# A change to a kernel

A Trainium2 kernel in raw Bass. Each change is traced through the code before it is run; then its result is given, and at the end why.

## The inputs

From the reference program:

~~~python
kernel_name = 'mk_xattn_ffn_d2_seqx_r4_5df01b'
~~~

The reference program's inputs, by name, type and shape:

~~~text
x: float32 [2, 1024, 256]
ctx_1024: float32 [2, 154, 256]
mask_SxS2_fk1: float32 [1024, 154]
L0_xattn_Wq: float32 [256, 256]
L0_xattn_bq: float32 [256]
L0_xattn_Wk: float32 [256, 256]
L0_xattn_bk: float32 [256]
L0_xattn_Wv: float32 [256, 256]
L0_xattn_bv: float32 [256]
L0_ffn_w_router: float32 [16, 256]
L0_ffn_gate_up_proj: float32 [16, 256, 1024]
L0_ffn_down_proj: float32 [16, 512, 256]
L0_ffn_w_gate: float32 [512, 256]
L0_ffn_w_up: float32 [512, 256]
L0_ffn_w_down: float32 [256, 512]
L1_xattn_fm_w: float32 [16, 16]
L1_xattn_fm_b: float32 [16]
L1_xattn_fc_w: float32 [256, 512]
L1_xattn_fc_b: float32 [256]
L1_ffn_centroids: float32 [64, 256]
L1_ffn_expert_biases: float32 [64]
L1_ffn_Ws_up: float32 [256, 128]
L1_ffn_Ws_down: float32 [128, 256]
L1_ffn_W_up: float32 [64, 256, 128]
L1_ffn_W_down: float32 [64, 128, 256]
~~~

## The kernel

This version passes the check below. Parts that the changes do not touch are left out, as marked.

~~~python
import math
from contextlib import ExitStack
import concourse.bass as bass
from concourse import mybir
F32 = mybir.dt.float32
F16 = mybir.dt.float16
I32 = mybir.dt.int32
U32 = mybir.dt.uint32
ALU = mybir.AluOpType
ACT = mybir.ActivationFunctionType
X_AXIS = mybir.AxisListType.X
P = 128
BANK = 512
LN_EPS = 1e-5
MASKED = -1000000000.0
def build(nc, x, ctxT, mask, WqT, bq, Wk, bk, Wv, bv, w_routerT, gate_up, down, w_gateT, w_upT, w_downT,
          fm_wT, fm_b, fc_wT, fc_b, centroidsT, expert_biases, Ws_up, Ws_down, W_up, W_down, out):
    TOK, D = x.shape
    NB, _, S2 = ctxT.shape
    NT = TOK // P
    TPB = NT // NB
    KC = D // P
    SL = S2 - P
    QS = float(D) ** -0.5
# ... lines 25 to 29 left out
    HD = fm_b.shape[0]
    NH = D // HD
    FD = 2 * HD
    HG = P // FD
    NG = NH // HG
    VW = FD + 1
# ... lines 36 to 38 left out
    RING = 8
    GROUPS0, GROUPS1 = NX0 // RING, NX1 // RING
    scaled0 = nc.dram_tensor("scaled0", [TOK, D], F32).ap()
    routed0 = nc.dram_tensor("routed0", [NX0 * P, D], F32).ap()
    normed1 = nc.dram_tensor("normed1", [TOK, D], F32).ap()
    routed1 = nc.dram_tensor("routed1", [NX1 * P, D], F32).ap()
    ctx = ExitStack()
    with ctx:
        def sb(name, shape, dt=F32):
            return ctx.enter_context(nc.sbuf_tensor(name, shape, dt))
        sems = {}
        STEPS = {}
        for shared, names in (
# ... lines 52 to 62 left out
            ("norm3_steps", ("x2", "stats3", "mv3", "var3", "xn3", "x2b")),
            ("norm4_steps", ("x3", "stats4", "mv4", "var4", "xn4")),
            ("router1_steps", ("hs1", "biased", "best1", "rep1", "sel1")),
            ("weights1_steps", ("w_exp1", "w_sig", "w_sel", "w_sum", "w_sume", "w_inv", "weight")),
# ... lines 67 to 72 left out
        def S(name):
            name = STEPS[name][0] if name in STEPS else name
            if name not in sems:
                sems[name] = ctx.enter_context(nc.semaphore(name))
            return sems[name]
        def nth(name, n):
            if name not in STEPS:
                return n
            _, step, steps = STEPS[name]
            return n * steps + (step - steps)
        def some(n):
            return not (isinstance(n, int) and n <= 0)
        X = sb("X", [P, NT, D])
# ... lines 86 to 134 left out
        R = sb("R", [P, E1 * KC * P + E1 * D])
        Q = sb("Q", [P, 11204])
# ... lines 137 to 153 left out
        WB = 4
# ... lines 155 to 177 left out
        NUP = E1 * KC * F1
        w_up1 = R[:, 0:NUP].rearrange("p (e c f) -> p e c f", e=E1, c=KC)
        w_dn1 = R[:, NUP:NUP + E1 * D].rearrange("p (e d) -> p e d", e=E1)
        LATE = 24
# ... lines 182 to 203 left out
        PS = ctx.enter_context(nc.psum_tensor("PS", [P, 8, BANK], F32))
        def bank(b):
            return PS[:, b, :]
# ... lines 207 to 209 left out
        def chunks(a):
            return a.rearrange("(c p) n -> p c n", p=P)
        def tile_loop(eng, body):
            body(0)
            with eng.Fori(1, NT - 1, 1) as t:
                body(t)
            body(NT - 1)
        def group_loop(eng, groups, body):
            body(0)
            with eng.Fori(1, groups - 1, 1) as n:
                body(n)
            body(groups - 1)
        def row(ap, t):
            return ap[:, bass.ts(t, 1), :].rearrange("p a d -> p (a d)")
        @block.sync
        def _(sp):
# ... lines 226 to 245 left out
            def store0(t):
                sp.wait_ge(S("xs0"), nth("xs0", t + 1))
                sp.dma_start(scaled0[bass.ts(t, P), :], xs0).then_inc(S("xs0_stored"), 16)
# ... lines 249 to 260 left out
            def out0(n, k):
                sp.wait_ge(S("y0"), n * RING + k + 1)
                sp.dma_start(routed0[bass.ts(n * RING + k, P), :], y0[:, k]).then_inc(S(f"rows_out{k}"), 16)
            def experts0(n):
                for k in range(RING):
                    load0(n, k)
                    if k >= WB:
                        out0(n, k - WB)
                    elif not (isinstance(n, int) and n == 0):
                        out0(n - 1, k + RING - WB)
# ... lines 271 to 277 left out
            EB = 8
            def store1(t):
                sp.wait_ge(S("xn4"), nth("xn4", t + 1))
                sp.dma_start(normed1[bass.ts(t, P), :], xn4).then_inc(S("xn4_stored"), 16)
# ... lines 282 to 294 left out
            def experts1(n):
                for k in range(RING):
                    sp.wait_ge(S("y1"), n * RING + k + 1)
                    sp.dma_start(routed1[bass.ts(n * RING + k, P), :], y1[:, k]).then_inc(S(f"rows_out{k}"), 16)
            group_loop(sp, GROUPS1, experts1)
            def store_out(t):
                sp.wait_ge(S("final"), t + 1)
                sp.dma_start(out_t[bass.ts(t, 1)].rearrange("a p d -> (a p) d"), row(X, t)).then_inc(S("out_stored"), 16)
# ... lines 303 to 313 left out
        def scalar_makes(k, L):
            return L == 1 and k % 2 == 1
        def route_table(pe, one_lo, one_hi, NX, pairs, L):
            def pair4(i, first, last):
                for k in range(4):
                    if scalar_makes(k, L):
                        pe.wait_ge(S("scalar_lo"), 2 * i + k // 2 + 1)
                    pe.wait_ge(S("one_hi"), NT * L + 4 * i + k + 1)
                    pe.matmul(bank(4)[:, 0:NX], one_lo[:, k, :], one_hi[:, k, 0:NX],
                              start=first and k == 0, stop=last and k == 3).then_inc(S("pair"), 1)
# ... lines 324 to 381 left out
                def tile8(t):
                    pair4(2 * t, t)
                    pair4(2 * t + 1, t)
# ... lines 385 to 391 left out
        def _(pe):
# ... lines 393 to 417 left out
            def xn1_T(u):
                pe.wait_ge(S("xn1"), u + 1)
                if some(u):
                    pe.wait_ge(S("xn1T"), nth("xn1T", u))
                for c in range(KC):
                    i = pe.transpose(bank(0)[:, c * P:(c + 1) * P], xn1[:, c * P:(c + 1) * P], ident[:, :])
                i.then_inc(S("xn1T_ps"), 1)
            def scores0(u, b):
                pe.wait_ge(S("xn1T"), nth("xn1T", u + 1))
                if some(u):
                    pe.wait_ge(S("s0"), nth("s0", u))
                for c in range(KC):
                    pe.matmul(bank(1)[:, 0:S2], xn1T[:, c, :], qk[:, b, c, :], start=(c == 0), stop=False)
                pe.matmul(bank(1)[:, 0:S2], ones_row[:, :], bqk[0:1, b, :], start=False, stop=True).then_inc(S("s0_ps"), 1)
            def probs0_T(u):
                pe.wait_ge(S("p0"), nth("p0", u + 1))
                if some(u):
                    pe.wait_ge(S("p0T"), nth("p0T", u))
                for c in range(2):
                    i = pe.transpose(bank(2)[:, c * P:(c + 1) * P], p0[:, c, :], ident[:, :])
                i.then_inc(S("p0T_ps"), 1)
            def attend0(u, b):
                pe.wait_ge(S("p0T"), nth("p0T", u + 1))
                if some(u):
                    pe.wait_ge(S("x1"), nth("x1", u))
                for c in range(2):
                    i = pe.matmul(bank(3)[:, 0:D], p0T[:, c, :], v0[:, b, c, :], start=(c == 0), stop=(c == 1))
                i.then_inc(S("attn0_ps"), 1)
            def xn2_T(u):
                pe.wait_ge(S("xn2"), nth("xn2", u + 1))
                if some(u):
                    pe.wait_ge(S("xn2T"), u)
                for c in range(KC):
                    i = pe.transpose(bank(4)[:, c * P:(c + 1) * P], xn2[:, c * P:(c + 1) * P], ident[:, :])
                i.then_inc(S("xn2T_ps"), 1)
            def logits0(t):
                pe.wait_ge(S("xn2T"), t + 1)
                for c in range(KC):
                    i = pe.matmul(bank(4)[:, D:D + E0], xn2T[:, c, :], wr[:, c, :], start=(c == 0), stop=(c == KC - 1))
                i.then_inc(S("lg0_ps"), 1)
            def hidden0(t, w, b, name):
                if some(t):
                    pe.wait_ge(S("h0"), nth("h0", t))
                for f in range(FC0):
                    for c in range(KC):
                        i = pe.matmul(bank(b)[:, f * P:(f + 1) * P], w[:, c, f * P:(f + 1) * P], xn2T[:, c, :], start=(c == 0), stop=(c == KC - 1))
                i.then_inc(S(name), 1)
# ... lines 465 to 594 left out
            pe.wait_ge(S("small1_in"), 16 * 6)
            def xn3_T(u):
                pe.wait_ge(S("xn3"), nth("xn3", u + 1))
                for c in range(KC):
                    i = pe.transpose(bank(7)[:, c * P:(c + 1) * P], xn3[:, c * P:(c + 1) * P], ident[:, :])
                i.then_inc(S("xn3T_ps"), 1)
            def features(u):
                pe.wait_ge(S("xn3T"), u + 1)
                for g in range(NG):
                    i = pe.matmul(bank(7)[:, g * P:(g + 1) * P], fm2[:, g % 2, :], xn3T[:, g // 2, :], start=True, stop=True)
                i.then_inc(S("qf_ps"), 1)
            def scores1(t, g, b):
                s = 2 * (g % 2)
                pe.wait_ge(S("qf"), t + 1)
                if some(NG * t + g - 1):
                    pe.wait_ge(S("prob"), NG * t + g - 1)
                for h in range(HG):
                    i = pe.matmul(bank(s + h // 2)[:, (h % 2) * S2:(h % 2 + 1) * S2], qf[:, g, :], kbd[:, b, HG * g + h, :], start=True, stop=True)
                i.then_inc(S("s1_ps"), 1)
            def probs1_T(t, g):
                p = g % 2
                pe.wait_ge(S("prob"), NG * t + g + 1)
                if some(NG * t + g):
                    pe.wait_ge(S("probT"), NG * t + g)
                for h in range(HG):
                    i = pe.transpose(bank(4)[:, h * P:(h + 1) * P], prob[:, p].rearrange("p (k h) -> p h k", h=HG)[:, h, 0:P], ident[:, :])
                i.then_inc(S("probT_ps"), 1)
                if some(NG * t + g):
                    pe.wait_ge(S("leftT"), NG * t + g)
                pe.transpose(bank(5)[0:SL * HG, 0:P], prob[:, p, P * HG:S2 * HG], ident[:, :]).then_inc(S("leftT_ps"), 1)
            def attend1(t, g, b):
                p = g % 2
                pe.wait_ge(S("leftT"), NG * t + g + 1)
                pe.wait_ge(S("probT"), NG * t + g + 1)
                if g % 2 == 0:
                    if some((NG // 2) * t + g // 2):
                        pe.wait_ge(S("of"), (NG // 2) * t + g // 2)
                o = bank(6)[:, p * HG * VW:(p + 1) * HG * VW]
                pe.matmul(o, leftT[0:SL * HG, p, :], vl[0:SL * HG, b, HG * g:HG * (g + 1), :].rearrange("p h v -> p (h v)"), start=True, stop=True)
                for h in range(HG):
                    i = pe.matmul(o[:, h * VW:(h + 1) * VW], probT[:, p, h, :], vb[:, b, HG * g + h, :], start=False, stop=True, skip_group_check=True)
                i.then_inc(S("o_ps"), 1)
            def of_T(t):
                pe.wait_ge(S("of"), (NG // 2) * (t + 1))
                for g in range(NG):
                    i = pe.transpose(bank(7)[:, g * P:(g + 1) * P], of[:, HG * g:HG * (g + 1), :].rearrange("p h f -> p (h f)"), ident[:, :])
                i.then_inc(S("ofT_ps"), 1)
            def project(t):
                pe.wait_ge(S("ofT"), t + 1)
                for g in range(NG):
                    i = pe.matmul(bank(7)[:, 0:D], ofT[:, g, :], fcw[:, g, :], start=(g == 0), stop=(g == NG - 1))
                i.then_inc(S("fc_ps"), 1)
            def xn4_T(t):
                pe.wait_ge(S("xn4"), nth("xn4", t + 1))
                for c in range(KC):
                    i = pe.transpose(bank(7)[:, c * P:(c + 1) * P], xn4[:, c * P:(c + 1) * P], ident[:, :])
                i.then_inc(S("xn4T_ps"), 1)
            def logits1(t):
                pe.wait_ge(S("xn4T"), t + 1)
                for c in range(KC):
                    pe.matmul(bank(7)[:, 0:E1], xn4T[:, c, :], cen[:, c, :], start=(c == 0), stop=(c == KC - 1))
                for c in range(KC):
                    i = pe.matmul(bank(7)[:, E1:E1 + P], wsu[:, c, :], xn4T[:, c, :], start=(c == 0), stop=(c == KC - 1))
                i.then_inc(S("lg1_ps"), 1)
            def shared1(t):
                pe.wait_ge(S("sel1"), nth("sel1", t + 1))
                pe.wait_ge(S("aff"), t + 1)
                pe.matmul(bank(7)[:, 0:D], hs1T, wsd, start=True, stop=True).then_inc(S("ffn1_ps"), 1)
            def ranks1(t):
                if some(t):
                    pe.wait_ge(S("sel_sum1"), nth("sel_sum1", t))
                pe.matmul(bank(7)[:, D:D + E1], tri[:, :], row(sel, t), start=True, stop=False)
                pe.matmul(bank(7)[:, D:D + E1], ones16[:, :], sel_sum[:, :], start=False, stop=True).then_inc(S("rank1_ps"), 1)
            def back_end1(t):
                shared1(t)
                ranks1(t)
            def attention1(t, b, b_next, behind=2, coming=True):
                scores1(t, 2, b)
                scores1(t, 3, b)
                if behind >= 2:
                    back_end1(t - 2)
                attend1(t, 0, b)
                if behind >= 2:
                    pe.wait_ge(S("x3s"), t - 1)
                    pe.wait_ge(S("rank1"), nth("rank1", t - 1))
                if coming:
                    xn3_T(t + 1)
                probs1_T(t, 1)
                if coming:
                    features(t + 1)
                attend1(t, 1, b)
                if behind:
                    if coming:
                        pe.wait_ge(S("qf"), t + 2)
                    of_T(t - 1)
                probs1_T(t, 2)
                if coming:
                    scores1(t + 1, 0, b_next)
                if behind:
                    project(t - 1)
                attend1(t, 2, b)
                probs1_T(t, 3)
                if coming:
                    scores1(t + 1, 1, b_next)
                if behind:
                    xn4_T(t - 1)
                attend1(t, 3, b)
                if behind:
                    logits1(t - 1)
                if coming:
                    probs1_T(t + 1, 0)
            xn3_T(0)
            features(0)
            scores1(0, 0, 0)
            scores1(0, 1, 0)
            probs1_T(0, 0)
            attention1(0, 0, 0, behind=0)
            attention1(1, 0, 0, behind=1)
            attention1(2, 0, 0)
            with pe.Fori(3, TPB - 1, 1) as t:
                attention1(t, 0, 0)
            attention1(TPB - 1, 0, NB - 1)
            with pe.Fori(TPB, NT - 1, 1) as t:
                attention1(t, NB - 1, NB - 1)
            attention1(NT - 1, NB - 1, NB - 1, coming=False)
            t = NT - 1
            back_end1(t - 1)
            pe.wait_ge(S("x3s"), t)
            pe.wait_ge(S("rank1"), nth("rank1", t))
            of_T(t)
            project(t)
            xn4_T(t)
            logits1(t)
            back_end1(t)
            pe.wait_ge(S("rank1"), nth("rank1", NT))
            route_counts(pe, E1, NX1, 1)
            route_table(pe, one_lo1, one_hi1, NX1, NT * TOP1, 1)
            def x1_T(n, k):
                j = n * RING + k
                p = k % 2
                pe.wait_ge(S(f"rows_in{k}"), 16 * (n + 1 + GROUPS0))
                for c in range(KC):
                    i = pe.transpose(bank(p)[:, c * P:(c + 1) * P], g1[:, k, c * P:(c + 1) * P], ident[:, :])
                i.then_inc(S("x1T_ps"), 1)
            def experts(at, count):
                _, e = nc.values_load_multi_w_load_instructions(expert_of[0:1, bass.ds(at, count)], engines=(pe.engine,), min_val=0, max_val=E1 - 1,
                                                                    skip_runtime_bounds_check_because="the row counts experts and stops at the last")
                return e
            def up1(n, k, e):
                j = n * RING + k
                p = k % 2
                pe.wait_ge(S("x1T"), j + 1)
                for c in range(KC):
                    i = pe.matmul(bank(2 + p)[:, 0:F1], x1T[:, p, c, :], w_up1[:, bass.ts(e, 1), c, :], start=(c == 0), stop=(c == KC - 1))
                i.then_inc(S("up1_ps"), 1)
            def h1_T(n, k):
                j = n * RING + k
                p = k % 2
                pe.wait_ge(S("h1"), j + 1)
                pe.transpose(bank(4 + p)[:, 0:P], h1[:, p, :], ident[:, :]).then_inc(S("h1T_ps"), 1)
            def down1(n, k, e):
                j = n * RING + k
                p = k % 2
                pe.wait_ge(S("h1T"), j + 1)
                if some(j - 1):
                    pe.wait_ge(S("y1"), j - 1)
                pe.matmul(bank(6 + p)[:, 0:D], h1T[:, p, :], w_dn1[:, bass.ts(e, 1), :], start=True, stop=True).then_inc(S("dn1_ps"), 1)
            kept = [pe.alloc_register(f"kept{i}") for i in range(2)]
            def experts1(n):
                first, final = (isinstance(n, int) and n == at for at in (0, GROUPS1 - 1))
                e = [experts(n * RING, 1)[0]]
# ... lines 766 to 796 left out
        def _(act):
# ... lines 798 to 807 left out
            def xn1_T(u):
                act.wait_ge(S("xn1T_ps"), nth("xn1T_ps", u + 1))
                if some(u):
                    act.wait_ge(S("s0_ps"), nth("s0_ps", u))
                act.activation(xn1T.rearrange("p c n -> p (c n)"), bank(0)[:, 0:D], ACT.Copy).then_inc(S("xn1T"), 1)
            def probs0(u):
                act.wait_ge(S("nm0"), nth("nm0", u + 1))
                if some(u):
                    act.wait_ge(S("p0T_ps"), nth("p0T_ps", u))
                if some(u):
                    act.wait_ge(S("rinv0"), nth("rinv0", u))
                act.activation(p0.rearrange("p c n -> p (c n)")[:, 0:S2], s0, ACT.Exp, bias=nm0[:, :], accum_out=rsum[:, :]).then_inc(S("p0"), 1)
            def probs0_T(u):
                act.wait_ge(S("p0T_ps"), nth("p0T_ps", u + 1))
                if some(u):
                    act.wait_ge(S("attn0_ps"), nth("attn0_ps", u))
                act.activation(p0T.rearrange("p c n -> p (c n)"), bank(2)[:, 0:2 * P], ACT.Copy).then_inc(S("p0T"), 1)
            def xn2_T(u):
                act.wait_ge(S("xn2T_ps"), nth("xn2T_ps", u + 1))
                if some(u):
                    act.wait_ge(S("up0_ps"), nth("up0_ps", u))
                act.activation(xn2T.rearrange("p c n -> p (c n)"), bank(4)[:, 0:D], ACT.Copy).then_inc(S("xn2T"), 1)
            def score0(t):
                act.wait_ge(S("best0"), nth("best0", t + 1))
                if some(t):
                    act.wait_ge(S("score0"), nth("score0", t))
                act.activation(sg_e[:, 0:1], best[:, 0:1], ACT.Exp, scale=-1.0).then_inc(S("sg0"), 1)
            def gate0(t):
                act.wait_ge(S("gate0_ps"), nth("gate0_ps", t + 1))
                if some(t):
                    act.wait_ge(S("ha0"), nth("ha0", t))
                act.activation(th0, bank(5), ACT.Tanh, scale=0.5).then_inc(S("th0"), 1)
# ... lines 840 to 876 left out
                act.wait_ge(S("vl_ps"), b + 1)
                act.activation(vl[0:SL * HG, b, :, 0:FD], bank(1)[0:SL * HG, :].rearrange("p (h f) -> p h f", h=NH), ACT.Exp).then_inc(S("vl"), 1)
            def x0_T(n, k):
                j = n * RING + k
                act.wait_ge(S("x0T_ps"), j + 1)
                if some(j - 1):
                    act.wait_ge(S("eu0_ps"), j - 1)
                act.activation(x0T[:, k % 2].rearrange("p c n -> p (c n)"), bank(4 + k % 2)[:, 0:D], ACT.Copy).then_inc(S("x0T"), 1)
            def silu0(n, k):
                j = n * RING + k
                act.wait_ge(S("eg0_ps"), j + 1)
                if some(j - 1):
                    act.wait_ge(S("e0T"), j - 1)
                act.activation(sg0[:, k % 2], bank(k % 2), ACT.Silu).then_inc(S("sg0x"), 1)
            def experts0(n):
                for k in range(RING):
                    silu0(n, k)
                    if k + 1 < RING:
                        x0_T(n, k + 1)
                    elif not (isinstance(n, int) and n == GROUPS0 - 1):
                        x0_T(n + 1, 0)
            x0_T(0, 0)
            group_loop(act, GROUPS0, experts0)
            def xn3_T(u):
                act.wait_ge(S("xn3T_ps"), nth("xn3T_ps", u + 1))
                act.activation(xn3T.rearrange("p c n -> p (c n)"), bank(7)[:, 0:D], ACT.Copy).then_inc(S("xn3T"), 1)
            def features(u):
                act.wait_ge(S("qf_ps"), nth("qf_ps", u + 1))
                if some(u):
                    act.wait_ge(S("s1_ps"), NG * u)
                act.activation(qf.rearrange("p g n -> p (g n)"), bank(7), ACT.Exp, bias=fmc).then_inc(S("qf"), 1)
            def probs1(t, g):
                act.wait_ge(S("nmax"), NG * t + g + 1)
                if some(NG * t + g - 1):
                    act.wait_ge(S("leftT_ps"), NG * t + g - 1)
                for h in range(HG):
                    src = bank(2 * (g % 2) + h // 2)[:, (h % 2) * S2:(h % 2 + 1) * S2]
                    i = act.activation(prob[:, g % 2].rearrange("p (k h) -> p h k", h=HG)[:, h, :], src, ACT.Exp, bias=nmax2[:, g % 2, h:h + 1])
                i.then_inc(S("prob"), 1)
            def probs1_T(t, g):
                act.wait_ge(S("leftT_ps"), NG * t + g + 1)
                if some(NG * t + g - 1):
                    act.wait_ge(S("o_ps"), NG * t + g - 1)
                act.activation(leftT[0:SL * HG, g % 2], bank(5)[0:SL * HG, 0:P], ACT.Copy).then_inc(S("leftT"), 1)
            def xn4_T(t):
                act.wait_ge(S("xn4T_ps"), nth("xn4T_ps", t + 1))
                act.activation(xn4T.rearrange("p c n -> p (c n)"), bank(7)[:, 0:D], ACT.Copy).then_inc(S("xn4T"), 1)
            def of_T(t):
                act.wait_ge(S("ofT_ps"), nth("ofT_ps", t + 1))
                if some(t):
                    act.wait_ge(S("fc_ps"), nth("fc_ps", t))
                act.activation(ofT.rearrange("p g n -> p (g n)"), bank(7), ACT.Copy).then_inc(S("ofT"), 1)
            def logits1(t):
                act.wait_ge(S("lg1_ps"), nth("lg1_ps", t + 1))
                if some(t):
                    act.wait_ge(S("hs1"), nth("hs1", t))
                act.activation(th1, bank(7)[:, E1:E1 + P], ACT.Tanh, scale=0.5).then_inc(S("th1"), 1)
                act.activation(row(weight, t), bank(7)[:, 0:E1], ACT.Copy).then_inc(S("aff"), 1)
            def attention1(t, behind=True, coming=True):
                probs1(t, 2)
                if coming:
                    xn3_T(t + 1)
                probs1_T(t, 1)
                if coming:
                    features(t + 1)
                probs1(t, 3)
                if behind:
                    of_T(t - 1)
                probs1_T(t, 2)
                if coming:
                    probs1(t + 1, 0)
                probs1_T(t, 3)
                if behind:
                    xn4_T(t - 1)
                if coming:
                    probs1(t + 1, 1)
                if behind:
                    logits1(t - 1)
                if coming:
                    probs1_T(t + 1, 0)
            xn3_T(0)
            features(0)
            probs1(0, 0)
            probs1(0, 1)
            probs1_T(0, 0)
            attention1(0, behind=False)
            attention1(1)
            with act.Fori(2, NT - 1, 1) as t:
                attention1(t)
            attention1(NT - 1, coming=False)
            of_T(NT - 1)
            xn4_T(NT - 1)
            logits1(NT - 1)
            act.wait_ge(S("aff"), NT)
            act.activation(weight[:, :, :], weight[:, :, :], ACT.Exp, scale=-1.0).then_inc(S("w_exp"), 1)
            def one_lo2(i):
                for k in (1, 3):
                    m = 4 * i + k
                    act.wait_ge(S("pair"), NT + m - 3)
                    act.activation(away[:, k // 2, :], iota16[:, 0:P], ACT.Abs, scale=-1.0, bias=slot_lo[:, bass.ts(m, 1)]).then_inc(S("away"), 1)
                for k in (1, 3):
                    act.wait_ge(S("away"), 2 * i + k // 2 + 1)
                    act.activation(one_lo1[:, k, :], away[:, k // 2, :], ACT.Relu, scale=-1.0, bias=one_col[:, :]).then_inc(S("scalar_lo"), 1)
            act.wait_ge(S("lo"), nth("lo", 2))
            one_lo2(0)
            with act.Fori(1, NT * TOP1 // 4, 1) as i:
                one_lo2(i)
            def x1_T(n, k):
                j = n * RING + k
                act.wait_ge(S("x1T_ps"), j + 1)
                act.activation(x1T[:, k % 2].rearrange("p c n -> p (c n)"), bank(k % 2)[:, 0:D], ACT.Copy).then_inc(S("x1T"), 1)
            def silu1(n, k):
                j = n * RING + k
                act.wait_ge(S("up1_ps"), j + 1)
                if some(j - 1):
                    act.wait_ge(S("h1T_ps"), j - 1)
                act.activation(h1[:, k % 2, :], bank(2 + k % 2)[:, 0:F1], ACT.Silu).then_inc(S("h1"), 1)
            def experts1(n):
                for k in range(RING):
                    silu1(n, k)
                    if k + 2 < RING:
                        x1_T(n, k + 2)
                    elif not (isinstance(n, int) and n == GROUPS1 - 1):
                        x1_T(n + 1, k + 2 - RING)
            x1_T(0, 0)
            x1_T(0, 1)
            group_loop(act, GROUPS1, experts1)
        @block.vector
        def _(dve):
            dve.memset(ones16[:, :], 1.0).then_inc(S("dve_const"), 1)
            dve.memset(ones_row[:, :], 1.0).then_inc(S("dve_const"), 1)
            dve.memset(neg_half[:, :], -0.5).then_inc(S("neg_half"), 1)
            dve.memset(fm2, 0.0).then_inc(S("zeroed"), 1)
            dve.memset(p0, 0.0).then_inc(S("dve_const"), 1)
            dve.memset(v0[:, :, 1, :], 0.0).then_inc(S("dve_const"), 1)
            dve.memset(sel_sum[:, :], 0.0).then_inc(S("dve_const"), 1)
            dve.wait_ge(S("x_in"), 64)
            for t in range(NT):
                dve.bn_stats(weight[:, t, 0:6], X[:, t, :]).then_inc(S("stats1"), 1)
            for t in range(NT):
                dve.wait_ge(S("stats1"), t + 1)
                dve.bn_aggr(mv_all[:, t, :], weight[:, t, 0:6]).then_inc(S("mv1"), 1)
            dve.wait_ge(S("mv1"), NT)
            dve.tensor_scalar(rstd_all[:, :], mv_all[:, :, 1], LN_EPS, None, ALU.add).then_inc(S("var1"), 1)
            dve.wait_ge(S("dve_const"), 5)
# ... lines 1022 to 1034 left out
            def norm1(u):
                if some(u):
                    dve.wait_ge(S("xn1T_ps"), nth("xn1T_ps", u))
                dve.tensor_scalar(xn1, row(X, u), row(mv_all, u)[:, 0:1], rstd_all[:, bass.ts(u, 1)], ALU.subtract, ALU.mult).then_inc(S("xn1"), 1)
            def softmax0(u, m):
                dve.wait_ge(S("s0_ps"), nth("s0_ps", u + 1))
                if some(u):
                    dve.wait_ge(S("p0"), nth("p0", u))
                dve.scalar_tensor_tensor(s0, row(msk, m), MASKED, bank(1)[:, 0:S2], ALU.mult, ALU.add).then_inc(S("s0"), 1)
                dve.wait_ge(S("s0"), nth("s0", u + 1))
                dve.tensor_reduce(nm0[:, :], s0, X_AXIS, ALU.max, negate=True).then_inc(S("nm0"), 1)
# ... lines 1046 to 1061 left out
            def norm_apply(t, name, dst):
                dve.wait_ge(S("rstd" + name), t + 1)
                dve.tensor_scalar(dst, row(X, t), mv[:, 0:1], rstd[:, :], ALU.subtract, ALU.mult).then_inc(S("xn" + name), 1)
            def norm2(u):
                if some(u):
                    dve.wait_ge(S("xn2T_ps"), u)
                norm_apply(u, "2", xn2)
# ... lines 1069 to 1093 left out
            def ranks0(t):
                dve.wait_ge(S("rank0_ps"), nth("rank0_ps", t + 1))
                dve.tensor_copy(row(rank, t)[:, 0:E0], bank(7)[:, 0:E0]).then_inc(S("rank0"), 1)
                dve.tensor_tensor(sel_sum[:, 0:E0], sel_sum[:, 0:E0], row(sel, t)[:, 0:E0], ALU.add).then_inc(S("sel_sum0"), 1)
            def gated0(t):
                dve.wait_ge(S("th0"), nth("th0", t + 1))
                dve.scalar_tensor_tensor(a0, th0, 1.0, bank(5), ALU.add, ALU.mult).then_inc(S("ha0"), 1)
            def hidden0(t):
                dve.wait_ge(S("ha0"), nth("ha0", t + 1))
                dve.wait_ge(S("up0_ps"), nth("up0_ps", t + 1))
                if some(t):
                    dve.wait_ge(S("ffn0_ps"), nth("ffn0_ps", t))
                dve.scalar_tensor_tensor(h0.rearrange("p c n -> p (c n)"), a0, 0.5, bank(6), ALU.mult, ALU.mult).then_inc(S("h0"), 1)
            def shared0(t):
                dve.wait_ge(S("ffn0_ps"), nth("ffn0_ps", t + 1))
                dve.tensor_tensor(row(X, t), row(X, t), bank(7)[:, 0:D], ALU.add).then_inc(S("x1s"), 1)
# ... lines 1110 to 1169 left out
            def out_x0(n, k):
                j = n * RING + k
                dve.wait_ge(S("dn0"), j + 1)
                if some(16 * n):
                    dve.wait_ge(S(f"rows_out{k}"), 16 * n)
                dve.tensor_copy(y0[:, k], bank(6 + k % 2)[:, 0:D]).then_inc(S("y0"), 1)
# ... lines 1176 to 1183 left out
            out_x0(GROUPS0 - 1, RING - 1)
            def residual2(u):
                dve.wait_ge(S("yg"), 16 * (u + 1))
                dve.tensor_tensor(row(X, u), row(X, u), yg, ALU.add).then_inc(S("x2"), 1)
                dve.wait_ge(S("x2"), nth("x2", u + 1))
                dve.sem_inc(S("waited_dve"), 1)
                norm_stats(u, "3")
            def norm3(u):
                if some(u):
                    dve.wait_ge(S("xn3T_ps"), nth("xn3T_ps", u))
                norm_apply(u, "3", xn3)
                dve.wait_ge(S("xn3"), nth("xn3", u + 1))
                dve.tensor_tensor(row(X, u), row(X, u), fcb, ALU.add).then_inc(S("x2b"), 1)
            def softmax1(t, g):
                dve.wait_ge(S("s1_ps"), NG * t + g + 1)
                if some(NG * t + g - 1):
                    dve.wait_ge(S("prob"), NG * t + g - 1)
                src = PS[:, 2 * (g % 2):2 * (g % 2) + 2, 0:2 * S2].rearrange("p b (h k) -> p b h k", h=2)
                dve.tensor_reduce(nmax2[:, g % 2, :].rearrange("p (b h) -> p b h", b=2), src, X_AXIS, ALU.max, negate=True).then_inc(S("nmax"), 1)
            def probs1_T(t, g):
                dve.wait_ge(S("probT_ps"), NG * t + g + 1)
                if some(NG * t + g - 1):
                    dve.wait_ge(S("o_ps"), NG * t + g - 1)
                dve.tensor_copy(probT[:, g % 2].rearrange("p h n -> p (h n)"), bank(4)).then_inc(S("probT"), 1)
            def heads(t, g):
                half = g // 2
                dve.wait_ge(S("o_ps"), NG * t + g + 1)
                if some((NG // 2) * t + half):
                    dve.wait_ge(S("of"), (NG // 2) * t + half)
                o = bank(6)[:, 0:2 * HG * VW].rearrange("p (h v) -> p h v", v=VW)
                dve.reciprocal(den[:, :], o[:, :, FD]).then_inc(S("den"), 1)
                dve.wait_ge(S("den"), (NG // 2) * t + half + 1)
                if half == 0:
                    if some(t):
                        dve.wait_ge(S("ofT_ps"), nth("ofT_ps", t))
                dve.tensor_tensor(of[:, 2 * HG * half:2 * HG * (half + 1), :], o[:, :, 0:FD], den[:, :].unsqueeze(2).broadcast_to([P, 2 * HG, FD]), ALU.mult).then_inc(S("of"), 1)
            def residual3(t):
                dve.wait_ge(S("fc_ps"), nth("fc_ps", t + 1))
                dve.wait_ge(S("x2b"), nth("x2b", t + 1))
                dve.tensor_tensor(row(X, t), row(X, t), bank(7)[:, 0:D], ALU.add).then_inc(S("x3"), 1)
                dve.wait_ge(S("x3"), nth("x3", t + 1))
                dve.sem_inc(S("waited_dve"), 1)
                norm_stats(t, "4")
            def norm4(t):
                if some(t):
                    dve.wait_ge(S("xn4T_ps"), nth("xn4T_ps", t))
                    dve.wait_ge(S("xn4_stored"), t * 16)
                norm_apply(t, "4", xn4)
            def router1(t):
                dve.wait_ge(S("lg1_ps"), nth("lg1_ps", t + 1))
                dve.wait_ge(S("th1"), t + 1)
                dve.wait_ge(S("aff"), t + 1)
                if some(t):
                    dve.wait_ge(S("ffn1_ps"), nth("ffn1_ps", t))
                dve.scalar_tensor_tensor(hs1T, th1, 1.0, bank(7)[:, E1:E1 + P], ALU.add, ALU.mult).then_inc(S("hs1"), 1)
                if some(t):
                    dve.wait_ge(S("sel1"), nth("sel1", t))
                dve.tensor_tensor(lg2[:, :], bank(7)[:, 0:E1], ebb, ALU.add).then_inc(S("biased"), 1)
                dve.wait_ge(S("biased"), nth("biased", t + 1))
                dve.sem_inc(S("waited_dve"), 1)
                dve.max(best[:, :], lg2[:, :]).then_inc(S("best1"), 1)
                dve.wait_ge(S("best1"), nth("best1", t + 1))
                dve.sem_inc(S("waited_dve"), 1)
                dve.match_replace(small[:, :], best[:, :], lg2[:, :], -3.0e38).then_inc(S("rep1"), 1)
                dve.wait_ge(S("rep1"), nth("rep1", t + 1))
                dve.tensor_tensor(row(sel, t), small[:, :], lg2[:, :], ALU.not_equal).then_inc(S("sel1"), 1)
            def back_end1(t):
                dve.wait_ge(S("rank1_ps"), nth("rank1_ps", t + 1))
                dve.scalar_tensor_tensor(row(X, t), bank(7)[:, 0:D], 0.5, row(X, t), ALU.mult, ALU.add).then_inc(S("x3s"), 1)
                dve.tensor_copy(row(rank, t), bank(7)[:, D:D + E1]).then_inc(S("rank1"), 1)
                dve.tensor_tensor(sel_sum[:, :], sel_sum[:, :], row(sel, t), ALU.add).then_inc(S("sel_sum1"), 1)
            def attention1(t, behind=2, coming=2):
                softmax1(t, 2)
                if behind >= 2:
                    back_end1(t - 2)
                softmax1(t, 3)
                if coming >= 2:
                    residual2(t + 2)
                probs1_T(t, 1)
                if coming >= 2:
                    norm3(t + 2)
                heads(t, 1)
                probs1_T(t, 2)
                if coming >= 1:
                    softmax1(t + 1, 0)
                if behind:
                    residual3(t - 1)
                probs1_T(t, 3)
                if behind:
                    norm4(t - 1)
                if coming >= 1:
                    softmax1(t + 1, 1)
                heads(t, 3)
                if coming >= 1:
                    probs1_T(t + 1, 0)
                if behind:
                    router1(t - 1)
            dve.wait_ge(S("small1_in"), 16 * 6)
            dve.memset(sel_sum[:, :], 0.0).then_inc(S("sums_zeroed"), 1)
            dve.wait_ge(S("sums_zeroed"), 1)
            residual2(0)
            norm3(0)
            residual2(1)
            norm3(1)
            softmax1(0, 0)
            softmax1(0, 1)
            probs1_T(0, 0)
            attention1(0, behind=0)
            attention1(1, behind=1)
            attention1(2)
            with dve.Fori(3, NT - 2, 1) as t:
                attention1(t)
            attention1(NT - 2, coming=1)
            attention1(NT - 1, coming=0)
            t = NT - 1
            back_end1(t - 1)
            residual3(t)
            norm4(t)
            router1(t)
            back_end1(t)
            dve.wait_ge(S("sel_sum1"), nth("sel_sum1", NT))
            dve.wait_ge(S("x3s"), NT)
            dve.sem_inc(S("attention1_done"), 1)
            dve.wait_ge(S("xn4_stored"), 16 * NT)
            dve.sem_inc(S("sel_total"), 1)
            route_vector(dve, slot_key, one_lo1, one_hi1, E1, NX1, TOP1, 1)
            dve.wait_ge(S("w_exp"), 1)
            dve.tensor_scalar(weight[:, :, :], weight[:, :, :], 1.0, None, ALU.add).then_inc(S("w_exp1"), 1)
            dve.wait_ge(S("w_exp1"), nth("w_exp1", 1))
            dve.reciprocal(weight[:, :, :], weight[:, :, :]).then_inc(S("w_sig"), 1)
            dve.wait_ge(S("w_sig"), nth("w_sig", 1))
            dve.tensor_tensor(weight[:, :, :], weight[:, :, :], sel[:, :, :], ALU.mult).then_inc(S("w_sel"), 1)
            dve.wait_ge(S("w_sel"), nth("w_sel", 1))
            dve.tensor_reduce(rstd_all[:, :], weight[:, :, :], X_AXIS, ALU.add).then_inc(S("w_sum"), 1)
            dve.wait_ge(S("w_sum"), nth("w_sum", 1))
            dve.tensor_scalar(rstd_all[:, :], rstd_all[:, :], 1e-8, None, ALU.add).then_inc(S("w_sume"), 1)
            dve.wait_ge(S("w_sume"), nth("w_sume", 1))
            dve.reciprocal(rstd_all[:, :], rstd_all[:, :]).then_inc(S("w_inv"), 1)
            dve.wait_ge(S("w_inv"), nth("w_inv", 1))
            dve.tensor_tensor(weight[:, :, :], weight[:, :, :], rstd_all[:, :].unsqueeze(2).broadcast_to([P, NT, E1]), ALU.mult).then_inc(S("weight"), 1)
            dve.wait_ge(S("weight"), nth("weight", 1))
            def h1_T(n, k):
                j = n * RING + k
                p = k % 2
                dve.wait_ge(S("h1T_ps"), j + 1)
                if some(j - 1):
                    dve.wait_ge(S("dn1_ps"), j - 1)
                dve.tensor_copy(h1T[:, p, :], bank(4 + p)[:, 0:P]).then_inc(S("h1T"), 1)
            def out_x1(n, k):
                j = n * RING + k
                dve.wait_ge(S("dn1_ps"), j + 1)
                dve.wait_ge(S(f"rows_out{k}"), 16 * (n + GROUPS0))
                dve.tensor_copy(y1[:, k], bank(6 + k % 2)[:, 0:D]).then_inc(S("y1"), 1)
            def lag(step, n, k, d):
                k -= d
                if k >= 0:
                    step(n, k)
                elif not (isinstance(n, int) and n == 0):
                    step(n - 1, k + RING)
            def slot_weight(t, k):
                m = t * TOP1 + k
                if some(m - TOP1 + 1):
                    dve.wait_ge(S("w_slot"), m - TOP1 + 1)
                dve.scalar_tensor_tensor(slot_junk[:, k, :], row(slot_key, t), slots[:, bass.ts(m, 1)], row(weight, t), ALU.is_equal, ALU.mult,
                                         accum_out=w_slot[:, bass.ts(m, 1)]).then_inc(S("w_slot"), 1)
            def experts1(n, weights):
                for k in range(RING):
                    lag(h1_T, n, k, 1)
                    lag(out_x1, n, k, 2)
                    if weights:
                        slot_weight(n, k)
            experts1(0, True)
            with dve.Fori(1, NT, 1) as n:
                experts1(n, True)
            with dve.Fori(NT, GROUPS1, 1) as n:
                experts1(n, False)
# ... lines 1360 to 1380 left out
        def _(pool):
            pool.memset(ident[:, :], 0.0).then_inc(S("pool_const"), 1)
            pool.memset(tri[:, :], 0.0).then_inc(S("pool_const"), 1)
            pool.memset(triinc[:, :], 0.0).then_inc(S("pool_const"), 1)
            pool.memset(head_at, 0.0).then_inc(S("pool_const"), 1)
            pool.wait_ge(S("pool_const"), 4)
            pool.affine_select(out=head_at, in_=head_at, compare_op=ALU.not_equal, fill=1.0, base=0, pattern=[[-1, HG], [-HG, SL]], channel_multiplier=1).then_inc(S("pool_const"), 1)
            pool.affine_select(out=ident[:, :], in_=ident[:, :], compare_op=ALU.not_equal, fill=1.0, base=0, pattern=[[-1, P]], channel_multiplier=1).then_inc(S("pool_const"), 1)
            pool.affine_select(out=tri[:, :], in_=tri[:, :], compare_op=ALU.is_ge, fill=1.0, base=0, pattern=[[-1, P]], channel_multiplier=1).then_inc(S("pool_const"), 1)
            pool.affine_select(out=triinc[:, :], in_=triinc[:, :], compare_op=ALU.is_gt, fill=1.0, base=0, pattern=[[-1, P]], channel_multiplier=1).then_inc(S("pool_const"), 1)
            pool.iota(iota16[:, :], pattern=[[1, NX1]], base=0, channel_multiplier=0, allow_small_or_imprecise_dtypes=True).then_inc(S("pool_const"), 1)
            pool.iota(step128[:, :], pattern=[[P, NT]], base=0, channel_multiplier=0, allow_small_or_imprecise_dtypes=True).then_inc(S("pool_const"), 1)
            pool.iota(token_id[:, :], pattern=[[P, NT]], base=0, channel_multiplier=1, allow_small_or_imprecise_dtypes=True).then_inc(S("pool_const"), 1)
            pool.wait_ge(S("pool_const"), 11)
            pool.sem_inc(S("consts"), 1)
            pool.memset(one_col[:, :], 1.0).then_inc(S("log_scale"), 1)
            pool.memset(log_scale[:, :], math.log(QS)).then_inc(S("log_scale"), 1)
            pool.memset(vl[:, :, :, FD:VW], 1.0).then_inc(S("setup1_zeroed"), 1)
            pool.memset(vb[:, :, :, FD:VW], 1.0).then_inc(S("setup1_zeroed"), 1)
            pool.wait_ge(S("neg_half"), 1)
            pool.wait_ge(S("var1"), 1)
            pool.tensor_tensor(out=rstd_all[:, :], in0=rstd_all[:, :], in1=neg_half[:, :], op=ALU.pow).then_inc(S("rstd1"), 1)
            def power(name, t):
                pool.wait_ge(S("var" + name), nth("var" + name, t + 1))
                pool.tensor_tensor(out=rstd[:, :], in0=var_eps[:, :], in1=neg_half[:, 0:1], op=ALU.pow).then_inc(S("rstd" + name), 1)
            pool.memset(kbd, 0.0).then_inc(S("setup1_zeroed"), 1)
            power("2", 0)
            with pool.Fori(1, NT, 1) as t:
                power("2", t)
            def gathers(i, L, src, dst, before):
                for s in range(2):
                    n = i * 2 + s
                    for k in range(RING):
                        if some(n * 16 + 16 * (before - 1)):
                            pool.wait_ge(S(f"rows_in{k}"), n * 16 + 16 * (before - 1))
                    pool.tensor_copy(idx8[:, s, :], token_of[:, bass.ts(n, RING)]).then_inc(S(f"idx{L}"), 1)
                    pool.wait_ge(S(f"idx{L}"), n + 1)
                    for k in range(RING):
                        if some(n * RING + k - RING + 1):
                            pool.wait_ge(S(f"x{L}T_ps"), n * RING + k - RING + 1)
                        pool.sem_inc(S("waited_pool"), 1)
                        pool.indirect_dma_start(out=dst[:, k, :], out_offset=None, in_=src,
                                                in_offset=bass.IndirectOffsetOnAxis(ap=idx8[:, s, k:k + 1], axis=0)).then_inc(S(f"rows_in{k}"), 16)
            pool.wait_ge(S("table"), 1)
            pool.wait_ge(S("xs0_stored"), 16 * NT)
            gathers(0, 0, scaled0, g0, 0)
            with pool.Fori(1, GROUPS0 // 2, 1) as i:
                gathers(i, 0, scaled0, g0, 0)
            for k in range(RING):
                pool.wait_ge(S(f"rows_out{k}"), 16 * GROUPS0)
            def gather_y0(u):
                if some(u):
                    pool.wait_ge(S("x2"), nth("x2", u))
                pool.tensor_copy(idx1[:, :], slot_i[:, bass.ts(u, 1)]).then_inc(S("idx_y"), 1)
                pool.wait_ge(S("idx_y"), u + 1)
                pool.sem_inc(S("waited_pool"), 1)
                pool.indirect_dma_start(out=yg, out_offset=None, in_=routed0, in_offset=bass.IndirectOffsetOnAxis(ap=idx1[:, 0:1], axis=0)).then_inc(S("yg"), 16)
            gather_y0(0)
            power("3", 0)
            gather_y0(1)
            power("3", 1)
            gather_y0(2)
            def norms(t, behind=True, coming=True):
                if coming:
                    power("3", t + 2)
                    if not (isinstance(t, int) and t == NT - 3):
                        gather_y0(t + 3)
                if behind:
                    power("4", t - 1)
            norms(0, behind=False)
            norms(1)
            with pool.Fori(2, NT - 3, 1) as t:
                norms(t)
            for t in range(NT - 3, NT + 1):
                norms(t, coming=(t + 2 < NT))
            pool.wait_ge(S("table"), 2)
            gathers(0, 1, normed1, g1, GROUPS0)
            with pool.Fori(1, GROUPS1 // 2, 1) as i:
                gathers(i, 1, normed1, g1, GROUPS0)
            def combine(i):
                for half in range(2):
                    t = i * 2 + half
                    for k in range(TOP1):
                        if some(16 * (i + (1 - half) * (GROUPS0 + GROUPS1))):
                            pool.wait_ge(S(f"rows_in{RING * half + k}"), 16 * (i + (1 - half) * (GROUPS0 + GROUPS1)))
                    pool.tensor_copy(idx8[:, half, :], slot_i[:, bass.ts(t, TOP1)]).then_inc(S("idx_c"), 1)
                    pool.wait_ge(S("idx_c"), t + 1)
                    for k in range(TOP1):
                        if some(TOP1 * t + k - 2 * TOP1 + 1):
                            pool.wait_ge(S("acc"), TOP1 * t + k - 2 * TOP1 + 1)
                        pool.sem_inc(S("waited_pool"), 1)
                        pool.indirect_dma_start(out=cg[:, half, k, :], out_offset=None, in_=routed1,
                                                in_offset=bass.IndirectOffsetOnAxis(ap=idx8[:, half, k:k + 1], axis=0)).then_inc(S(f"rows_in{RING * half + k}"), 16)
            for k in range(RING):
                pool.wait_ge(S(f"rows_out{k}"), 16 * (GROUPS0 + GROUPS1))
            combine(0)
            with pool.Fori(1, NT // 2, 1) as i:
                combine(i)
_OUT = ((2, 1024, 256), "float32")
def _layout(inputs):
    import numpy as np
    a = {k: np.asarray(v) for k, v in inputs.items()}
    named = {
        "x": a["x"].reshape(-1, a["x"].shape[-1]),
        "ctxT": a["ctx_1024"].transpose(0, 2, 1),
        "mask": a["mask_SxS2_fk1"],
        "WqT": a["L0_xattn_Wq"].T, "bq": a["L0_xattn_bq"].reshape(-1, P).T,
        "Wk": a["L0_xattn_Wk"], "bk": a["L0_xattn_bk"].reshape(-1, P).T,
        "Wv": a["L0_xattn_Wv"], "bv": a["L0_xattn_bv"],
        "w_routerT": a["L0_ffn_w_router"].T,
        "gate_up": a["L0_ffn_gate_up_proj"], "down": a["L0_ffn_down_proj"],
        "w_gateT": a["L0_ffn_w_gate"].T, "w_upT": a["L0_ffn_w_up"].T, "w_downT": a["L0_ffn_w_down"].T,
        "fm_wT": a["L1_xattn_fm_w"].T, "fm_b": a["L1_xattn_fm_b"],
        "fc_wT": a["L1_xattn_fc_w"].T, "fc_b": a["L1_xattn_fc_b"],
        "centroidsT": a["L1_ffn_centroids"].T, "expert_biases": a["L1_ffn_expert_biases"],
        "Ws_up": a["L1_ffn_Ws_up"], "Ws_down": a["L1_ffn_Ws_down"],
        "W_up": a["L1_ffn_W_up"], "W_down": a["L1_ffn_W_down"],
    }
    return {k: np.ascontiguousarray(v) for k, v in named.items()}
def kernel(**inputs):
    import concourse.bacc as bacc
    from concourse.bass_utils import run_bass_kernel_spmd as run
    nc = bacc.Bacc("TRN2", target_bir_lowering=False, num_devices=1)
    arrays, args = {}, {}
    for name, a in _layout(inputs).items():
        arrays[f"in_{name}"] = a
        args[name] = nc.dram_tensor(f"in_{name}", a.shape, mybir.dt.from_np(a.dtype), kind="ExternalInput").ap()
    result = nc.dram_tensor("out_x", [_OUT[0][0] * _OUT[0][1], _OUT[0][2]], F32, kind="ExternalOutput").ap()
    build(nc, **args, out=result)
    r = run(nc, [arrays], core_ids=[0])
    return r.results[0]["out_x"].reshape(_OUT[0])
~~~

## The check

Each version is built for the chip and then run in the instruction-level simulator with its race detector on. The run must end, and the outputs must be finite and agree with the reference within bounds. A version can fail by a data race, a semaphore race, a deadlock, NaN or inf, wrong values, a read of memory that it has not written, or a refusal by the build. The simulator fills memory that was never written with NaN and refuses most reads of bytes that still belong to an earlier tile.

## Change 1, to the kernel above

~~~diff
--- before.py
+++ after.py
@@ -670,39 +670,39 @@
                 ranks1(t)
             def attention1(t, b, b_next, behind=2, coming=True):
                 scores1(t, 2, b)
+                attend1(t, 0, b)
+                probs1_T(t, 1)
                 scores1(t, 3, b)
                 if behind >= 2:
                     back_end1(t - 2)
-                attend1(t, 0, b)
+                attend1(t, 1, b)
                 if behind >= 2:
                     pe.wait_ge(S("x3s"), t - 1)
                     pe.wait_ge(S("rank1"), nth("rank1", t - 1))
                 if coming:
                     xn3_T(t + 1)
-                probs1_T(t, 1)
+                probs1_T(t, 2)
                 if coming:
                     features(t + 1)
-                attend1(t, 1, b)
+                attend1(t, 2, b)
                 if behind:
                     if coming:
                         pe.wait_ge(S("qf"), t + 2)
                     of_T(t - 1)
-                probs1_T(t, 2)
                 if coming:
                     scores1(t + 1, 0, b_next)
                 if behind:
                     project(t - 1)
-                attend1(t, 2, b)
                 probs1_T(t, 3)
                 if coming:
                     scores1(t + 1, 1, b_next)
+                attend1(t, 3, b)
                 if behind:
                     xn4_T(t - 1)
-                attend1(t, 3, b)
+                if coming:
+                    probs1_T(t + 1, 0)
                 if behind:
                     logits1(t - 1)
-                if coming:
-                    probs1_T(t + 1, 0)
             xn3_T(0)
             features(0)
             scores1(0, 0, 0)
@@ -934,15 +934,15 @@
                 act.activation(row(weight, t), bank(7)[:, 0:E1], ACT.Copy).then_inc(S("aff"), 1)
             def attention1(t, behind=True, coming=True):
                 probs1(t, 2)
+                probs1_T(t, 1)
+                probs1(t, 3)
                 if coming:
                     xn3_T(t + 1)
-                probs1_T(t, 1)
+                probs1_T(t, 2)
                 if coming:
                     features(t + 1)
-                probs1(t, 3)
                 if behind:
                     of_T(t - 1)
-                probs1_T(t, 2)
                 if coming:
                     probs1(t + 1, 0)
                 probs1_T(t, 3)
@@ -950,10 +950,9 @@
                     xn4_T(t - 1)
                 if coming:
                     probs1(t + 1, 1)
+                    probs1_T(t + 1, 0)
                 if behind:
                     logits1(t - 1)
-                if coming:
-                    probs1_T(t + 1, 0)
             xn3_T(0)
             features(0)
             probs1(0, 0)
@@ -1253,17 +1252,19 @@
                 dve.tensor_copy(row(rank, t), bank(7)[:, D:D + E1]).then_inc(S("rank1"), 1)
                 dve.tensor_tensor(sel_sum[:, :], sel_sum[:, :], row(sel, t), ALU.add).then_inc(S("sel_sum1"), 1)
             def attention1(t, behind=2, coming=2):
+                if behind >= 2:
+                    router1(t - 2)
                 softmax1(t, 2)
+                probs1_T(t, 1)
+                softmax1(t, 3)
                 if behind >= 2:
                     back_end1(t - 2)
-                softmax1(t, 3)
+                heads(t, 1)
+                probs1_T(t, 2)
                 if coming >= 2:
                     residual2(t + 2)
-                probs1_T(t, 1)
                 if coming >= 2:
                     norm3(t + 2)
-                heads(t, 1)
-                probs1_T(t, 2)
                 if coming >= 1:
                     softmax1(t + 1, 0)
                 if behind:
@@ -1276,8 +1277,6 @@
                 heads(t, 3)
                 if coming >= 1:
                     probs1_T(t + 1, 0)
-                if behind:
-                    router1(t - 1)
             dve.wait_ge(S("small1_in"), 16 * 6)
             dve.memset(sel_sum[:, :], 0.0).then_inc(S("sums_zeroed"), 1)
             dve.wait_ge(S("sums_zeroed"), 1)
@@ -1296,6 +1295,7 @@
             attention1(NT - 2, coming=1)
             attention1(NT - 1, coming=0)
             t = NT - 1
+            router1(t - 1)
             back_end1(t - 1)
             residual3(t)
             norm4(t)
~~~

### Trace

1. Hunks, in order.
 - PE `attention1`: `attend1(t, 0)` and `probs1_T(t, 1)` move ahead of `scores1(t, 3)`. `attend1(t, 1)`, `probs1_T(t, 2)` and `attend1(t, 2)` move ahead of `of_T(t - 1)`. `attend1(t, 3)` moves ahead of `xn4_T(t - 1)`, and `probs1_T(t + 1, 0)` ahead of `logits1(t - 1)`. Banks 0-7; semaphores `s1_ps`, `o_ps`, `of`, `probT_ps`, `leftT_ps`, `ofT_ps`.
 - ACT: `probs1_T(t, 1)`, `probs1(t, 3)` and `probs1_T(t, 2)` move earlier; `logits1` goes last. Buffers `prob`, `leftT`, `qf`, `th1`.
 - DVE: `router1(t - 2)` opens the trip instead of `router1(t - 1)` closing it. `probs1_T(t, 1)`, `heads(t, 1)` and `probs1_T(t, 2)` move ahead of `residual2`. Buffers `probT`, `den`, `of`.
 - DVE tail: `router1(t - 1)` is added before `back_end1(t - 1)`.

2. Is `router1` run once per tile? Trips 2..NT-1 run tiles 0..NT-3. The tail runs NT-2, then the existing call runs NT-1. Start of trip t+1 is the same queue position as end of trip t, so the DVE stream keeps its order here. The count is complete.

3. Is bank 7 safe around the router? `logits1(t-1)` is the last PE use in trip t. The next is `shared1(t-1)`, which waits `sel1` for t and `aff >= t`, after both readers. At t=0 no back end runs, and `scores1(1, 0)` waits `qf >= 2` before `xn3_T(2)`. Closed by those waits.

4. Are score banks and `prob` slots safe? `scores1(t, 3)` writes banks 2 and 3 after `prob >= 4t+2`, which covers `probs1(t, 1)`. `probs1(t, 3)` on ACT overwrites slot 1 after `leftT_ps >= 4t+2`; the matching transpose now precedes `scores1(t, 3)` on PE. ACT `features(t+1)` needs `s1_ps >= 4t+4`, and `scores1(t, 3)` is issued before PE `features`. These hold.

5. Bank 6: `attend1(t, 0)` waits `of >= 2t`, so both head halves of t-1 have been read. `attend1(t, 2)` waits `of >= 2t+1`, which is raised by `heads(t, 1)`. The data is guarded; what remains is whether that increment can arrive in time.

6. What does `heads(t, 1)` need? There `half = 0`. It waits `o_ps >= 4t+2`, `of >= 2t` and its own `den`. Then `if half == 0: if some(t): dve.wait_ge(S("ofT_ps"), nth("ofT_ps", t))`: the transposes of tile t-1 must have read `of` before it is overwritten. `S("ofT_ps")` for tile t-1 is raised only by PE `of_T(t - 1)`.

7. Where is `of_T(t - 1)` on PE now? The new order in trip t is `attend1(t, 1)`, the `x3s`/`rank1` waits, `xn3_T(t + 1)`, `probs1_T(t, 2)`, `features(t + 1)`, `attend1(t, 2)`, `qf` wait, `of_T(t - 1)`. In the old order `of_T(t - 1)` preceded `attend1(t, 2)`.

8. Run t=0. `behind=0`, and `some(0)` is false, so `heads(0, 1)` skips the `ofT_ps` wait and raises `of` to 1. `attend1(0, 2)` waits `of >= 1` and passes; `heads(0, 3)` raises `of` to 2. Trip 0 ends normally.

9. Run t=1, `behind=1`, no back end.
 - PE: `attend1(1, 0)` waits `of >= 2`, met. `attend1(1, 1)` raises `o_ps` to 6. `xn3_T(2)`, `probs1_T(1, 2)` and `features(2)` go through. `attend1(1, 2)` then waits `of >= (NG // 2) * 1 + 1 = 3` (four groups fit the `half` and bank layout), with `of` at 2.
 - DVE: `heads(1, 1)` gets `o_ps >= 6` and `of >= 2`, computes `den`, then waits for one `of_T`, namely `of_T(0)`. It has never been issued: its first call is behind `attend1(1, 2)` on the PE queue.
 - ACT: `of_T(0)` waits on the same missing PE increment.

 PE waits for DVE's `of`, and DVE waits for PE's `ofT_ps`. The cycle is closed.

10. Can anything else break it? Only `heads` raises `of`, and the next `heads` is behind the blocked one. The step table containing `ofT_ps` is partly left out, but whatever group it belongs to, `nth("ofT_ps", 1)` names tile 0's increment, and any later member of a group would also be behind it. TensorE's reorder window, as the Trainium skill's TensorE page describes it, pulls only weight loads ahead; matmuls, transposes included, stay in program order, so `of_T(0)` cannot overtake.

11. Remaining places: the tail trip NT-1 has the same order and would meet the same cycle. `probs1_T(t + 1, 0)` before `logits1(t - 1)` touches banks 4 and 5 only, guarded by `probT` and `leftT`. The left-out `norm_stats` and `route_vector` do not decide this.

12. Weighing: the cycle at t=1 occurs on every schedule and needs no data or timing condition. No earlier race appears in the traced moves. The forecast is a deadlock in the second trip of layer-1 attention, between PE `attend1(1, 2)` and DVE `heads(1, 1)`.

Verdict before the run: it deadlocks (chance of passing: 2 in 100).

### Result

The version deadlocked.

~~~text
DeadlockException: Deadlock detected!
simulate(): machine quiescent with 9 timeline(s) still parked — deadlock:
  Core 0: PE waits for DVE, DVE waits for PE.
  The program has branches, so an instruction said to be still to come may never run.
  Core 0: PE is stuck at I-2474 (EventSemaphore, just before kernel.py:633): probT (Sem190) is 6 and must be >= 7. DVE I-6029 (TensorCopy, kernel.py:1206) would add 1, but comes 2 instructions after I-6026, where DVE is stuck; 17 more instructions would add to it.
  Core 0: DVE is stuck at I-6026 (TensorTensor, kernel.py:1218): projection1_psum (Sem193) is 0 and must be >= 1. PE I-2485 (Matmult, kernel.py:640) would add 1, but comes 10 instructions after I-2474, where PE is stuck; 41 more instructions would add to it.
  Core 0: SP is stuck at I-8241 (FusedRegOps, just before kernel.py:281): norm4_steps (Sem124) is 0 and must be >= 5. DVE I-6050 (TensorTensor, kernel.py:1222) would add 1, but comes 15 instructions after I-6026, where DVE is stuck; 29 more instructions would add to it.
  Core 0: ACT is stuck at I-4629 (Activation, kernel.py:928): projection1_psum (Sem193) is 0 and must be >= 1. PE I-2485 (Matmult, kernel.py:640) would add 1, but comes 10 instructions after I-2474, where PE is stuck; 41 more instructions would add to it.
  Core 0: PL is stuck at I-7575 (Te
~~~

## Trying a fix

Step 9 found this cycle. PE is parked in `attend1(1, 2)` one wait earlier than stated: `probT` is 6, needs 7, and that copy follows DVE's blocked `heads(1, 1)`. DVE needs `projection1_psum` 1 from `of_T(0)`. The message's Pool line is cut.

~~~diff
--- before.py
+++ after.py
@@ -685,9 +685,9 @@
                 if coming:
                     features(t + 1)
-                attend1(t, 2, b)
                 if behind:
                     if coming:
                         pe.wait_ge(S("qf"), t + 2)
                     of_T(t - 1)
+                attend1(t, 2, b)
                 if coming:
                     scores1(t + 1, 0, b_next)
~~~

`of_T(t - 1)` now needs only `of >= 2t` and `qf >= t + 2`; ACT reaches that `features` without `heads(t, 1)`. DVE can then copy `probT` and release `attend1(t, 2)`. Bank 7 keeps its `qf` guard, bank 6 its `of` guard, and counts and step order stay. Later waits trace through both ends of the loop. The remaining risk is a fault in left-out helpers or in the moved score and router work that the deadlock hid. Chance of passing: 90 in 100.

The patched version passed the check.

The pass confirms the order repair in the simulator; the patched version was not run on a chip. The patch cures the fault, with every wait kept. It gives up one part of the change, `attend1(t, 2, b)` ahead of `of_T(t - 1)`, while `probs1_T(t, 2)` stays ahead. The forecast's "needs only" omits the last trip, where `coming` is false and no `qf` wait is issued. The same lines also mend that trip.

## Why change 1 failed

The deciding rule comes from the code: a wait cannot be met by an increment queued behind it, or behind another engine's wait that it must itself release. Before the change, `of_T(t - 1)` stood ahead of `attend1(t, 2, b)`, so the transposes that free `of` were issued before PE waited for work behind `heads(t, 1)`. A chip would hang too: the Trainium skill's debugging-hangs page lists unsatisfiable semaphore waits as a cause.

The trace in hindsight. The forecast was right. Steps 6 and 7 decided it, by pairing the `ofT_ps` wait in `heads(t, 1)` with the moved `of_T(t - 1)`. Step 1 is false where it counts `attend1(t, 1)` among the calls that move ahead of PE `of_T(t - 1)`: it already stood ahead of that call, and of the calls listed there only `probs1_T(t, 2)` and `attend1(t, 2)` cross it. Step 9 is false in "`attend1(1, 2)` then waits `of >= (NG // 2) * 1 + 1 = 3`": the `probT` wait comes first and parks PE. Its closing "PE waits for DVE's `of`" should likewise name `probT`. The `of` >= 3 wait is a real second block on the same cycle, never reached. Step 10 argued without the left-out step table, and the message agrees with it.

To carry over. When calls are reordered across engine queues, check for each blocking call, wait by wait in written order, that the needed increment is not queued behind it on its engine or behind another engine's stuck wait. Include slot-reuse waits such as `ofT_ps` in `heads`, on the first trip where `some(t)` holds.
